# A change to a kernel

A Trainium2 kernel in raw Bass. Each change is traced through the code before it is run; then its result is given, and at the end why.

## The inputs

From the reference program:

~~~python
kernel_name = 'mk_dlrm_tower_d1_rec_e3d1f9'
~~~

The reference program's inputs, by name, type and shape:

~~~text
r_x: float32 [1024, 2048]
ids: int32 [1024, 4]
tbl_0: float32 [100000, 4]
tbl_1: float32 [10000, 4]
tbl_2: float32 [10000, 4]
tbl_3: float32 [1000000, 4]
W_top1: float32 [2560, 512]
b_top1: float32 [512]
W_top2: float32 [512, 256]
b_top2: float32 [256]
W_top3: float32 [256, 1]
L0_rec_er_W1: float32 [2048, 2048]
L0_rec_er_b1: float32 [2048]
L0_rec_er_g1: float32 [2048]
L0_rec_er_be1: float32 [2048]
L0_rec_er_W2: float32 [2048, 2048]
L0_rec_er_b2: float32 [2048]
L0_rec_ei_W1: float32 [2048, 2048]
L0_rec_ei_b1: float32 [2048]
L0_rec_ei_g1: float32 [2048]
L0_rec_ei_be1: float32 [2048]
L0_rec_ei_W2: float32 [2048, 2048]
L0_rec_ei_b2: float32 [2048]
L0_rec_Wq_r: float32 [512, 512]
L0_rec_bq_r: float32 [512]
L0_rec_Wq_i: float32 [512, 512]
L0_rec_bq_i: float32 [512]
L0_rec_Wk_r: float32 [512, 512]
L0_rec_bk_r: float32 [512]
L0_rec_Wk_i: float32 [512, 512]
L0_rec_bk_i: float32 [512]
L0_rec_Wv_r: float32 [512, 512]
L0_rec_bv_r: float32 [512]
L0_rec_Wv_i: float32 [512, 512]
L0_rec_bv_i: float32 [512]
L0_rec_Wo_r: float32 [512, 512]
L0_rec_bo_r: float32 [512]
L0_rec_Wo_i: float32 [512, 512]
L0_rec_bo_i: float32 [512]
L0_rec_int_Wr: float32 [4, 512, 512]
L0_rec_int_Wi: float32 [4, 512, 512]
L0_rec_meas_Mr: float32 [512, 512]
L0_rec_meas_Mi: float32 [512, 512]
L0_rec_post_W: float32 [512, 512]
L0_rec_post_b: float32 [512]
L0_rec_post_g: float32 [512]
L0_rec_post_be: float32 [512]
~~~

## The kernel

This version passes the check below. Parts that the changes do not touch are left out, as marked.

~~~python
from contextlib import ExitStack
import concourse.bass as bass
import numpy as np
from concourse import mybir
ALU = mybir.AluOpType
ACT = mybir.ActivationFunctionType
AX_X = mybir.AxisListType.X
F32 = mybir.dt.float32
F32R = mybir.dt.float32r
BF16 = mybir.dt.bfloat16
U32 = mybir.dt.uint32
P = 128
# ... lines 13 to 18 left out
D = 512
DT = D // P
N = 4
# ... lines 22 to 25 left out
MAG_EPS = 1e-8
# ... lines 27 to 34 left out
def encoder_stage(nc, xT, w_enc, enc_vec, b_top1, s_dram, t_dram):
# ... lines 36 to 45 left out
    with ExitStack() as ctx:
        def sb(name, shape, dt):
            return ctx.enter_context(nc.sbuf_tensor(name, shape, dt))
        def sem(name):
            return ctx.enter_context(nc.semaphore(name))
# ... lines 51 to 74 left out
        w_hi_made, w_lo_made, w_used = sem("w_hi_made"), sem("w_lo_made"), sem("w_used")
# ... lines 76 to 82 left out
        START_AT_ONE = [w_lo_made, w_used, summed, sq_summed, *stored]
        START_AT_TWO = [tile_out, gelu_made, hid_lo_made]
        mm_ps = ctx.enter_context(nc.psum_tensor("enc_mm", [P, 2, HB], F32))
# ... lines 86 to 92 left out
        def _(sp):
# ... lines 94 to 97 left out
            def load_chunk(tile, source, ch):
                if not isinstance(tile, int) or tile > 0:
                    sp.wait_ge(w_lo_made, 1 + (tile - 1) * CHUNKS + ch + 1)
# ... lines 101 to 120 left out
        def _(pool):
# ... lines 122 to 127 left out
            with pool.Fori(0, HALVES * HT + 1) as tile:
                for ch in range(CHUNKS):
                    pool.wait_ge(w_hi_made, tile * CHUNKS + ch + 1)
                    low_part(nc.gpsimd, w_lo[:, ch], w_raw[:, ch], w_hi[:, ch]).then_inc(w_lo_made, 1)
        @block.scalar
        def _(act):
            def high_of_chunk(tile, ch):
                act.wait_ge(w_in[ch], 16 * (tile + 1))
                if not isinstance(tile, int):
                    act.wait_ge(w_used, 1 + (tile - 1) * CHUNKS + ch + 1)
                nc.scalar.copy(w_hi[:, ch], w_raw[:, ch]).then_inc(w_hi_made, 1)
            def square(h, e, k):
# ... lines 140 to 142 left out
                nc.scalar.activation(norm[:, 0], pre[e][:, k, :], ACT.Square).then_inc(squared, 1)
# ... lines 144 to 200 left out
        def _(dve):
            dve.wait_ge(consts_set, 2)
            with dve.Fori(0, HALVES) as h:
# ... lines 204 to 206 left out
                for g in (L1_R, L1_I, L2_R):
# ... lines 208 to 211 left out
                    for part in range(2):
# ... lines 213 to 219 left out
                        with dve.Fori(part * IT // 2, (part + 1) * IT // 2) as it:
                            for j in range(2):
                                f = 2 * it + j
                                for second in range(2):
# ... lines 224 to 227 left out
                                    if part == 0:
# ... lines 229 to 232 left out
                                        nc.vector.tensor_tensor(acc2[:], acc2[:], norm[:, 0],
                                                                ALU.add).then_inc(sq_summed, 1)
# ... lines 235 to 242 left out
                                if g != L2_R:
# ... lines 244 to 247 left out
                                    nc.vector.tensor_tensor(acc[:], acc[:], pre[ENC[g]][:, f, :],
                                                            ALU.add).then_inc(summed, 1)
        @block.tensor
        def _(pe):
# ... lines 252 to 256 left out
            def product_tile(h, g, f, slot, first=False, mean=None):
                nth = h * HT + START[g] + f
                for ch in range(CHUNKS):
                    if g in (L2_R, L2_I):
                        pe.wait_ge(hid_lo_made, 2 + (2 * h + ENC[g]) * FT + (ch + 1) * CK)
                    pe.wait_ge(w_lo_made, 1 + CHUNKS * nth + ch + 1)
                    if ch == 0:
                        pe.wait_ge(tile_out, 2 + nth - 1)
                    for kk in range(CK):
# ... lines 266 to 268 left out
                        mm = mm3(nc, mm_ps[:, slot], (w_hi[:, ch, kk, :], w_lo[:, ch, kk, :]),
                                 (moving[g][0][:, k, :], moving[g][1][:, k, :]), k == 0, k == FT - 1)
                    mm.then_inc(w_used, 1)
# ... lines 272 to 286 left out
def attention_stage(nc, s_dram, w_qkv, b_qk, b_v, mask_dram, ident_dram, o_dram):
# ... lines 288 to 292 left out
    PIECES = 6
    PN = 2 * DT * P
    VF = HPP * HD
    SLOTS = 2 * DT
    PROJ, QKB, VB = 12, 8, 4
    NPROJ, NS, NAV = 3, 2, 2
    Q16 = PAIRS * G * 2
    LAST = PASSES * BT - 1
    with ExitStack() as ctx:
        def sb(name, shape, dt):
            return ctx.enter_context(nc.sbuf_tensor(name, shape, dt))
        def sem(name):
            return ctx.enter_context(nc.semaphore(name))
        w_hi, w_lo = sb("wq_hi", [P, PIECES, PN], F32R), sb("wq_lo", [P, PIECES, PN], F32R)
# ... lines 307 to 324 left out
        ident = sb("att_ident", [P, P], F32)
        eps = sb("mag_eps", [P, 1], F32)
        proj_ps = ctx.enter_context(nc.psum_tensor("proj_ps", [P, NPROJ, 512], F32))
        s_ps = ctx.enter_context(nc.psum_tensor("s_ps", [P, NS, 512], F32))
        tr_ps = ctx.enter_context(nc.psum_tensor("wt_ps", [P, 512], F32))
        av_ps = ctx.enter_context(nc.psum_tensor("av_ps", [P, NAV, 512], F32))
        consts_in, eps_set = sem("att_consts_in"), sem("att_eps_set")
        w_in = [sem("wq_in_0"), sem("wq_in_1")]
        w_hi_made, w_lo_made = sem("wq_hi_made"), sem("wq_lo_made")
# ... lines 334 to 346 left out
        def follows(k):
            return not isinstance(k, int) or k > 0
# ... lines 349 to 359 left out
        def _(sp):
            def load_w(p, i):
                if p == 0 and i >= 2:
                    sp.wait_ge(w_lo_made, i - 1)
                if p == 1 and i < 2:
                    sp.wait_ge(w_lo_made, PIECES - 1 + i)
                if p == 1 and i >= 2:
                    sp.wait_ge(w2_lo_made, i - 1)
                nth = p * PIECES + i
# ... lines 369 to 396 left out
            sp.dma_start(ident[:], ident_dram).then_inc(consts_in, 16)
            for i in range(2, PIECES):
# ... lines 399 to 420 left out
        def _(act):
# ... lines 422 to 507 left out
            act.wait_ge(eps_set, 1)
# ... lines 509 to 523 left out
        def _(pool):
            nc.gpsimd.memset(eps[:], MAG_EPS / HD).then_inc(eps_set, 1)
# ... lines 526 to 537 left out
            def split_w(i):
                pool.wait_ge(w_in[i % 2], 16 * (PIECES // 2 + i // 2 + 1))
# ... lines 540 to 558 left out
            for i in range(4, PIECES):
# ... lines 560 to 564 left out
        def _(dve):
            def low_of_w(i):
                dve.wait_ge(w_hi_made, i + 1)
                low_part(nc.vector, w_lo[:, i], w_stage[:, i % 2], w_hi[:, i]).then_inc(w_lo_made, 1)
# ... lines 569 to 572 left out
            def low_of_qk(k, i):
# ... lines 574 to 576 left out
                for h in range(2):
                    head = head_base + 2 * j + h
                    hi, lo = (qs[to, part, h] if is_q else kk[to, part, h, 0] for part in range(2))
                    ins = nc.vector.scalar_tensor_tensor(
                        lo.rearrange("p g x -> p (g x)"), proj_ps[h * HD:(h + 1) * HD, i % NPROJ],
                        bqk[to, 1 - is_q, head:head + 1], hi.rearrange("p g x -> p (g x)").bitcast(F32),
                        ALU.add, ALU.subtract)
# ... lines 584 to 599 left out
            def masked(k, j):
# ... lines 601 to 608 left out
                nc.vector.tensor_reduce(arai[:, j], prod[:].rearrange("p g (x b) -> p (g x) b", b=GB), AX_X,
                                        ALU.add).then_inc(reduced, 1)
# ... lines 611 to 614 left out
            def magnitude2(k):
# ... lines 616 to 619 left out
                nc.vector.tensor_tensor(mag[:], both[:, :, 0], both[:, :, 1], ALU.add).then_inc(sq_ready, 1)
# ... lines 621 to 625 left out
            def weights(k):
                dve.wait_ge(exp_made, k + 1)
                chained(k, 3, nc.vector.tensor_reduce(tot[:], mag[:], AX_X, ALU.add))
# ... lines 629 to 684 left out
        def _(pe):
# ... lines 686 to 689 left out
            def w_ready(k, i):
                if isinstance(k, int) and i % 2 == 0:
                    if k == 0:
                        pe.wait_ge(w_lo_made, piece_of(i) + 1)
                    if k == BT:
                        pe.wait_ge(w2_lo_made, piece_of(i) + 1)
            def project(k, i):
# ... lines 697 to 700 left out
                for dt in range(DT):
# ... lines 702 to 705 left out
                    mm = mm3(nc, proj_ps[:, i % NPROJ], (w_hi[:, piece, cols], w_lo[:, piece, cols]),
                             (s_hi[:, slot], s_lo[:, slot]), dt == 0, dt == DT - 1)
                mm.then_inc(proj_done, 1)
            def values(k, i):
# ... lines 710 to 713 left out
                for half in range(2):
                    g = 2 * gp + half
                    for dt in range(DT):
                        of = [t[:, ri * DT + dt, g * P:(g + 1) * P] for t in (s_hi, s_lo)]
                        cols = slice(dt * VF, (dt + 1) * VF)
                        mm = mm3(nc, proj_ps[:, i % NPROJ, half * VF:(half + 1) * VF], of,
                                 (w_hi[:, piece, cols], w_lo[:, piece, cols]), dt == 0, dt == DT - 1)
                mm.then_inc(proj_done, 1)
            def scores(k, j):
# ... lines 723 to 726 left out
                for g in range(G):
                    if follows(k) or j or g >= NS:
                        pe.wait_ge(s_masked, u * G + g - NS + 1)
                    for h in range(2):
                        mm = mm3(nc, s_ps[:, g % NS, h * 2 * P:(h + 1) * 2 * P],
                                 (qs[:, 0, h, g], qs[:, 1, h, g]), (kk[:, 0, h, :, g], kk[:, 1, h, :, g]), True, True)
                    mm.then_inc(s_done, 1)
            def turned(k, grp):
# ... lines 735 to 738 left out
                for q in range(4):
                    tr = nc.tensor.transpose(tr_ps[:, q * P:(q + 1) * P], wbd[:, 4 * grp + q], ident[:])
                tr.then_inc(tr_done, 1)
            def attend(k, h):
# ... lines 743 to 749 left out
                for g in range(G):
                    q = j * 2 * G + g * 2 + h % 2
                    mm = mm3(nc, av_ps[:, h % NAV, g * P:(g + 1) * P],
                             [t[:, g, h].rearrange("p r d -> p (r d)") for t in (v_hi, v_lo)],
                             (wt_hi[:, q], wt_lo[:, q]), True, True)
                mm.then_inc(av_done, 1)
# ... lines 756 to 790 left out
def mixing_stage(nc, o_dram, w_o, b_o, w_int, r_dram, ids, tables, idx, strength):
# ... lines 792 to 795 left out
    WO_BANKS, RI_BANKS = 3, 4
    RAW = 8
    RI = 3
    with ExitStack() as ctx:
        def sb(name, shape, dt):
            return ctx.enter_context(nc.sbuf_tensor(name, shape, dt))
        def sem(name):
            return ctx.enter_context(nc.semaphore(name))
# ... lines 804 to 811 left out
        wo_ps = ctx.enter_context(nc.psum_tensor("wo_ps", [P, WO_BANKS, COLS], F32))
        ri_ps = ctx.enter_context(nc.psum_tensor("ri_ps", [P, RI_BANKS, D], F32))
# ... lines 814 to 816 left out
        w_hi_made, w_lo_made = sem("mix_w_hi_made"), sem("mix_w_lo_made")
# ... lines 818 to 836 left out
        def _(sp):
            sp.dma_start(bo[:], b_o).then_inc(consts_in, 16)
            def load_o(pair, step, nth):
                for ri in range(2):
                    if not isinstance(nth, int) or nth > 0:
                        sp.wait_ge(ot_lo_made, ((nth - 1) * 2 + ri + 1) * DT)
                    for t in range(T):
                        for et in range(DT):
                            src = o_dram[step * T + t, ri, et * P:(et + 1) * P, pair * NP:(pair + 1) * NP]
                            to = o_raw[:, ri, et].rearrange("p (n t b) -> p t n b", n=NP, t=T)[:, t]
                            sp.dma_start(to, src).then_inc(o_in[ri], 16)
            def load_w(i):
                if i >= RAW:
                    sp.wait_ge(w_lo_made, i - RAW + 1)
# ... lines 851 to 855 left out
            with sp.Fori(1, STEPS) as step:
                load_o(0, step, step)
# ... lines 858 to 862 left out
            with sp.Fori(1, STEPS) as step:
                load_o(1, step, step + STEPS)
# ... lines 865 to 873 left out
        def _(pool):
            for i in range(TOTAL):
# ... lines 876 to 884 left out
                low_part(nc.gpsimd, w_piece(i)[1], w_raw[:, i % RAW], w_piece(i)[0]).then_inc(w_lo_made, 1)
            pool.wait_ge(gathered, 16 * BT * N)
        @block.scalar
        def _(act):
            act.wait_ge(consts_in, 16)
            def high_of_out(nth, part):
                ri, et = part // DT, part % DT
                act.wait_ge(o_in[ri], 16 * T * DT * (nth + 1))
                if not isinstance(nth, int) or nth > 0:
                    act.wait_ge(wo_done, nth * 2 * DT)
                nc.scalar.copy(ot_hi[:, ri, et], o_raw[:, ri, et]).then_inc(ot_hi_made, 1)
            def step_body(pair, step, pieces=(), following=True):
                nth = pair * STEPS + step
                for ri in range(2):
                    for dt in range(DT):
# ... lines 900 to 903 left out
                        if not isinstance(nth, int) or nth > 0:
# ... lines 905 to 907 left out
                for g in range(G):
# ... lines 909 to 914 left out
                    if not isinstance(nth, int) or nth * G + g >= 2:
# ... lines 916 to 922 left out
                    act.dma_start(r_dram[step * T + t, :, pair * NP + n], ri_out[:, slot]).then_inc(r_stored[slot], 16)
# ... lines 924 to 927 left out
            with act.Fori(1, STEPS) as step:
                step_body(0, step)
            step_body(1, 0, range(FIRST, TOTAL))
            with act.Fori(1, STEPS - 1) as step:
                step_body(1, step)
            step_body(1, STEPS - 1, following=False)
        @block.vector
        def _(dve):
# ... lines 936 to 940 left out
            def step_body(nth, following=True):
                for ri in range(2):
                    for dt in range(DT):
                        dve.wait_ge(at_hi_made, nth * 2 * DT + ri * DT + dt + 1)
                        nc.vector.scalar_tensor_tensor(at_lo[:, ri, dt], wo_ps[:, (ri * DT + dt) % WO_BANKS],
                                                       bo[:, ri, dt:dt + 1], at_hi[:, ri, dt].bitcast(F32),
                                                       ALU.add, ALU.subtract).then_inc(at_lo_made, 1)
# ... lines 948 to 962 left out
        def _(pe):
            def step_body(nth, pair, following=True):
                for ri in range(2):
                    for dt in range(DT):
                        i = nth * 2 * DT + ri * DT + dt
                        if not (isinstance(i, int) and i < WO_BANKS):
                            pe.wait_ge(at_lo_made, i - WO_BANKS + 1)
                        for et in range(DT):
                            if dt == 0:
                                pe.wait_ge(ot_lo_made, nth * 2 * DT + ri * DT + et + 1)
                                pe.wait_ge(w_lo_made, ri * DT + et + 1)
                            cols = slice(dt * P, (dt + 1) * P)
                            mm = mm3(nc, wo_ps[:, (ri * DT + dt) % WO_BANKS], (wo_hi[:, ri, et, cols], wo_lo[:, ri, et, cols]),
                                     (ot_hi[:, ri, et], ot_lo[:, ri, et]), et == 0, et == DT - 1)
                        mm.then_inc(wo_done, 1)
                pe.wait_ge(at_lo_made, (nth + 1) * 2 * DT)
                for g in range(G):
                    n = g // T
                    cols = slice(g * P, (g + 1) * P)
                    for q, terms in enumerate([[(0, 0)], [(1, 1)], [(0, 1), (1, 0)]]):
                        bank = (RI * g + q) % RI_BANKS
                        i = nth * G + g
                        if not (isinstance(nth, int) and RI * g + q < RI_BANKS):
# ... lines 986 to 988 left out
                        for x, (a, m) in enumerate(terms):
                            for dt in range(DT):
                                if g % T == 0:
                                    pe.wait_ge(w_lo_made, WO_PIECES + pair * WI_PIECES + (n * 2 + m) * DT + dt + 1)
                                mm = mm3(nc, ri_ps[:, bank], (at_hi[:, a, dt, cols], at_lo[:, a, dt, cols]),
                                         (wi_hi[:, n, m, dt], wi_lo[:, n, m, dt]),
                                         x == 0 and dt == 0, x == len(terms) - 1 and dt == DT - 1)
                        mm.then_inc(ri_done, 1)
            step_body(0, 0)
            with pe.Fori(1, STEPS) as step:
                step_body(step, 0)
            with pe.Fori(STEPS, 2 * STEPS - 1) as step:
                step_body(step, 1)
            step_body(2 * STEPS - 1, 1, following=False)
class Chain:
    def __init__(self, engine, semaphore, per_tile):
        self.engine, self.semaphore, self.per_tile, self.tile, self.n = engine, semaphore, per_tile, 0, 0
    def start(self, tile):
        self.tile, self.n = tile, 0
    def step(self, instruction):
        self.n += 1
        instruction.then_inc(self.semaphore, 1)
        self.engine.wait_ge(self.semaphore, self.tile * self.per_tile + self.n)
def top_stage(nc, r_dram, t_dram, strength, w_head, w_top2, head_rows, ident_dram, y_dram):
# ... lines 1013 to 1018 left out
    FACTORS = 3
    with ExitStack() as ctx:
        def sb(name, shape, dt):
            return ctx.enter_context(nc.sbuf_tensor(name, shape, dt))
        def sem(name):
            return ctx.enter_context(nc.semaphore(name))
# ... lines 1025 to 1029 left out
        ident = sb("top_ident", [P, P], F32)
        diag = sb("diag", [P, 2 * NP, P], F32)
        r = sb("states", [P, 2, N, 2, D], F32)
        sq = sb("sq", [P, 2, 2, D], F32)
        inv = sb("inv", [P, N, D], F32)
        zero = sb("zero", [P, N, D], BF16)
        zeros = sb("zeros", [P, 2, D], BF16)
        unit = sb("unit", [P, N, 2, D], F32)
        pair = sb("pair", [P, 2, D], F32)
        cos = sb("cos", [P, 2, D], F32)
        factor = sb("factor", [P, FACTORS, D], F32)
        wt = sb("wt", [P, N, D], F32)
        sup = sb("sup", [P, 2, D], F32)
        st_hi, st_lo = sb("st_hi", [P, 3, DT, P], F32R), sb("st_lo", [P, 3, DT, P], F32R)
        xt_hi, xt_lo = sb("xt_hi", [P, DT, P], F32R), sb("xt_lo", [P, DT, P], F32R)
        tx = sb("tx", [P, DT, P], F32)
        msq = sb("msq", [P, 2, D], F32)
        row = sb("row", [P, D], F32)
        neg_mean = sb("neg_mean", [P, 1], F32)
        ssq, rn, rs = sb("ssq", [P, 1], F32), sb("rn", [P, 1], F32), sb("rs", [P, 1], F32)
        eps_ln = sb("eps_ln", [P, 1], F32)
        tiny, one = sb("tiny", [P, 1], F32), sb("one", [P, 1], F32)
        y = sb("y_sb", [P, BT], F32)
        def bank(name):
            return ctx.enter_context(nc.psum_tensor(name, [P, D], F32))
        m_ps = [bank("mr_ps"), bank("mi_ps")]
        wt_ps = [bank(f"wt_ps_{j}") for j in range(N)]
        t_ps, layer_ps = bank("t_ps"), bank("layer_ps")
        ident_in, rows_in = sem("top_ident_in"), sem("rows_in")
        eps_set = sem("eps_set")
        w_in = [sem(f"top_w_in_{stage}") for stage in range(4)]
        w_hi_made, w_lo_made = sem("top_w_hi_made"), sem("top_w_lo_made")
        r_in, tx_in = [sem("r_in_0"), sem("r_in_1")], sem("tx_in")
        sq_made, abs2_made, zero_made, abs_made, inv_made = (
# ... lines 1064 to 1070 stand in the diff
        row_t, xt_hi_made, xt_lo_made = sem("row_t"), sem("xt_hi_made"), sem("xt_lo_made")
# ... lines 1072 to 1079 stand in the diff
        def w_piece(part, i):
            if i < WP:
                return (w_hi, w_lo)[part][:, i]
            return (w2_hi, w2_lo)[part][:].rearrange("p a n -> p (a n)")[:, (i - WP) * D:(i - WP + 1) * D]
        def w_stage(i):
            return (sup, msq)[i % STAGES // 2][:, i % 2]
        def some(tile, count):
            return not isinstance(tile, int) or count > 0
        def in_steps(engine, step):
            for s in range(4):
                step(s, s % 2, True, s >= 1, s >= 2, s >= 3)
            with engine.Fori(2, BT // 2) as k:
                for slot in range(2):
                    step(2 * k + slot, slot, True, True, True, True)
            for s in range(BT, BT + 3):
                step(s, s % 2, False, s < BT + 1, s < BT + 2, True)
        block = ctx.enter_context(nc.Block())
        @block.sync
        def _(sp):
            def load_r(i, slot):
                sp.dma_start(r[:, slot], r_dram[i]).then_inc(r_in[slot], 16)
            def load_tx(i):
                if some(i, i):
                    sp.wait_ge(top1_done, i)
                src = t_dram[:, :, bass.ds(i * P, P)].rearrange("t p b -> p t b")
                sp.dma_start(tx[:], src).then_inc(tx_in, 16)
            load_r(0, 0)
            sp.dma_start(ident[:], ident_dram).then_inc(ident_in, 16)
            load_r(1, 1)
            for i in range(PIECES):
                if i >= STAGES:
                    sp.wait_ge(w_lo_made, i - STAGES + 1)
                src = w_head[:, i] if i < WP else w_top2[:, 2 * (i - WP):2 * (i - WP) + 2].rearrange("p a n -> p (a n)")
                sp.dma_start(w_stage(i), src).then_inc(w_in[i % STAGES], 16)
            sp.dma_start(rows[:], head_rows.partition_broadcast(P)).then_inc(rows_in, 16)
            load_tx(0)
            sp.wait_ge(wz_made, N)
            load_r(2, 0)
            sp.wait_ge(wz_made, 2 * N)
            load_r(3, 1)
            with sp.Fori(2, BT // 2) as k:
                for slot in range(2):
                    i = 2 * k + slot
                    sp.wait_ge(wz_made, (i - 1) * N)
                    load_r(i, slot)
                    load_tx(i - 3)
            for i in range(BT - 3, BT):
                load_tx(i)
            sp.wait_ge(y_made, BT)
            sp.dma_start(y_dram, y[:]).then_inc(y_stored, 16)
            sp.wait_ge(y_stored, 16)
        @block.gpsimd
        def _(pool):
            nc.gpsimd.memset(eps_ln[:], LN_EPS).then_inc(eps_set, 1)
            nc.gpsimd.memset(tiny[:], TINY).then_inc(eps_set, 1)
# ... lines 1135 to 1144 stand in the diff
            def add_cosine(i, p):
                nth = i * NP + p
                if some(i, nth - FACTORS + 1):
                    pool.wait_ge(wt_added, nth - FACTORS + 1)
                pool.wait_ge(cos_made, nth + 1)
                nc.gpsimd.tensor_tensor(factor[:, p % FACTORS], zeros[:, p % 2], cos[:, p % 2],
                                        ALU.add).then_inc(factor_made, 1)
            def squares_sum(i, n):
                if some(i, i):
                    pool.wait_ge(unit_made, i * N)
                pool.wait_ge(sq_made, i * N + n + 1)
                nc.gpsimd.tensor_tensor(inv[:, n], sq[:, n % 2, 0], sq[:, n % 2, 1], ALU.add).then_inc(abs2_made, 1)
            def weighted(i, slot):
                for n in range(N):
                    pool.wait_ge(wt_made, i * N + n + 1)
                    pool.wait_ge(cos_made, (i + 1) * NP)
                    by = wt[:, n].unsqueeze(1).broadcast_to([P, 2, D])
                    nc.gpsimd.tensor_tensor(unit[:, n], r[:, slot, n], by, ALU.mult).then_inc(wz_made, 1)
            def step(s, slot, i, w, m, l):
                if w:
                    for n in range(N):
                        unit_vector(s - 1, 1 - slot, n)
                    for p in range(4):
                        add_cosine(s - 1, p)
                if i:
                    squares_sum(s, 0)
                    squares_sum(s, 1)
                if w:
                    for p in range(4, NP):
                        add_cosine(s - 1, p)
                if i:
                    squares_sum(s, 2)
                    squares_sum(s, 3)
                if w:
                    weighted(s - 1, 1 - slot)
            in_steps(pool, step)
        @block.scalar
        def _(act):
            def s_ij(i, a, b):
                return strength[:].rearrange("p t s -> p (t s)")[:, bass.ds(i * N * N + a * N + b, 1)]
            def high_of_w(pieces):
                for i in pieces:
                    act.wait_ge(w_in[i % STAGES], 16 * (i // STAGES + 1))
                    nc.scalar.copy(w_piece(0, i), w_stage(i)).then_inc(w_hi_made, 1)
            def squares(i, slot, n):
                if n == 0:
                    act.wait_ge(r_in[slot], 8 * (i - slot) + 16)
                if some(i, i * N + n - 1):
                    act.wait_ge(abs2_made, i * N + n - 1)
                nc.scalar.activation(sq[:, n % 2], r[:, slot, n], ACT.Square).then_inc(sq_made, 1)
            def root(i, n):
                act.wait_ge(abs2_made, i * N + n + 1)
                if n == 0 and some(i, i):
                    act.wait_ge(cos_made, i * NP)
                nc.scalar.activation(zero[:, n], inv[:, n], ACT.Relu, bias=one[:],
                                     scale=-1.0 / TINY).then_inc(zero_made, 1)
                nc.scalar.activation(inv[:, n], inv[:, n], ACT.Sqrt, bias=tiny[:]).then_inc(abs_made, 1)
            def diagonals(i):
                act.wait_ge(ident_in, 16)
                if some(i, i):
                    act.wait_ge(wt_added, i * NP)
                for p, (a, b) in enumerate(PAIRS):
                    nc.scalar.activation(diag[:, 2 * p], ident[:], ACT.Copy, scale=s_ij(i, a, b))
                    nc.scalar.activation(diag[:, 2 * p + 1], ident[:], ACT.Copy,
                                         scale=s_ij(i, b, a)).then_inc(diag_made, 1)
            def weights(i):
                act.wait_ge(wt_added, (i + 1) * NP)
                if some(i, i):
                    act.wait_ge(wz_made, i * N)
                for j in range(N):
# ... lines 1215 to 1225 stand in the diff
                for a, (part, scale) in enumerate([(0, 1.0), (1, 1.0), (1, -1.0)]):
                    act.wait_ge(sup_t, 2 * i + part + 1)
                    nc.scalar.activation(st_hi[:, a].rearrange("p t b -> p (t b)"), m_ps[part][:], ACT.Copy,
                                         scale=scale).then_inc(st_hi_made, 1)
            def measure_squares(i):
                for part in range(2):
                    act.wait_ge(measured, 2 * i + part + 1)
                    act.wait_ge(ssq_made, i + 1)
                    nc.scalar.activation(msq[:, part], m_ps[part][:], ACT.Square).then_inc(msq_made, 1)
            def amplitude(i):
                act.wait_ge(amp2_made, i + 1)
                act.wait_ge(rn_made, i + 1)
                nc.scalar.activation(msq[:, 0], msq[:, 0], ACT.Sqrt, scale=rn[:]).then_inc(amp_made, 1)
            def row_high(i, nth):
                act.wait_ge(row_t, 3 * i + nth + 1)
                if some(i, i + nth):
                    act.wait_ge((top2_done, post_done, top1_done)[nth], i if nth == 0 else i + 1)
                nc.scalar.copy(xt_hi[:].rearrange("p t b -> p (t b)"), t_ps[:]).then_inc(xt_hi_made, 1)
            def post_root(i):
                act.wait_ge(mean_made, i + 1)
                nc.scalar.activation(t_ps[:], row[:], ACT.Square, bias=neg_mean[:], accum_out=rs[:]).then_inc(var_made, 1)
                act.wait_ge(var_made, i + 1)
                nc.scalar.activation(rs[:], rs[:], ACT.Sqrt, bias=eps_ln[:], scale=1.0 / D).then_inc(std_made, 1)
            def post_gelu(i):
                act.wait_ge(ln_made, i + 1)
                nc.scalar.activation(row[:], row[:], ACT.Gelu).then_inc(z_made, 1)
            def top1_relu(i):
                act.wait_ge(top1_done, i + 1)
# ... lines 1254 to 1261 stand in the diff
                    high_of_w(range(PIECES // 2))
                if i:
                    squares(s, slot, 0)
                    squares(s, slot, 1)
                if l:
                    post_root(s - 3)
                    post_gelu(s - 3)
                    row_high(s - 3, 1)
                if i:
                    squares(s, slot, 2)
                    squares(s, slot, 3)
                if m:
                    measure_squares(s - 2)
                    amplitude(s - 2)
                if isinstance(s, int) and s == 1:
                    high_of_w(range(PIECES // 2, PIECES))
                if i:
                    root(s, 0)
                    root(s, 1)
                if w:
                    weights(s - 1)
                if l:
                    top1_relu(s - 3)
                    row_high(s - 3, 2)
                if i:
                    root(s, 2)
                    root(s, 3)
                if m:
                    row_high(s - 2, 0)
            act.wait_ge(eps_set, 3)
            in_steps(act, step)
# ... lines 1293 to 1299 stand in the diff
                for i in pieces:
                    dve.wait_ge(w_hi_made, i + 1)
                    low_part(nc.vector, w_piece(1, i), w_stage(i), w_piece(0, i)).then_inc(w_lo_made, 1)
            def reciprocal(i, n):
                dve.wait_ge(abs_made, i * N + n + 1)
                nc.vector.reciprocal(inv[:, n], inv[:, n]).then_inc(inv_made, 1)
            def cosine(i, p):
                if p == 0:
                    weigh.start(i)
                a, b = PAIRS[p]
                nth = i * NP + p
                if some(i, nth - 1):
                    dve.wait_ge(factor_made, nth - 1)
                if p == 0:
                    dve.wait_ge(zero_made, (i + 1) * N)
                nc.vector.tensor_tensor(zeros[:, p % 2], zero[:, a], zero[:, b], ALU.add)
                dve.wait_ge(unit_made, i * N + b + 1)
                if some(i, nth):
# ... lines 1318 to 1343 stand in the diff
                    dve.wait_ge(st_hi_made, 3 * i + (1 if a == 0 else 3))
                    lo, hi = (t[:, a].rearrange("p t b -> p (t b)") for t in (st_lo, st_hi))
                    if a < 2:
                        low_part(nc.vector, lo, m_ps[part][:], hi).then_inc(st_lo_made, 1)
                    else:
                        nc.vector.scalar_tensor_tensor(lo, m_ps[part][:], -1.0, hi.bitcast(F32),
                                                       ALU.mult, ALU.subtract).then_inc(st_lo_made, 1)
            def amplitude2(i):
                dve.wait_ge(msq_made, 2 * i + 2)
                nc.vector.tensor_tensor(msq[:, 0], msq[:, 0], msq[:, 1], ALU.add).then_inc(amp2_made, 1)
            def row_low(i, nth):
                dve.wait_ge(xt_hi_made, 3 * i + nth + 1)
                lo, hi = (t[:].rearrange("p t b -> p (t b)") for t in (xt_lo, xt_hi))
                low_part(nc.vector, lo, t_ps[:], hi).then_inc(xt_lo_made, 1)
            def post_stats(i):
                layers.start(i)
                dve.wait_ge(rows_in, 16)
                dve.wait_ge(post_done, i + 1)
                layers.step(nc.vector.scalar_tensor_tensor(row[:], layer_ps[:], 0.0, post_b, ALU.add, ALU.add,
                                                           accum_out=neg_mean[:]))
                nc.vector.tensor_scalar(neg_mean[:], neg_mean[:], -1.0 / D, None, ALU.mult).then_inc(mean_made, 1)
            def post_norm(i):
                dve.wait_ge(std_made, i + 1)
                layers.step(nc.vector.reciprocal(rs[:], rs[:]))
                layers.step(nc.vector.scalar_tensor_tensor(row[:], row[:], neg_mean[:, 0:1], post_g,
                                                           ALU.add, ALU.mult))
                nc.vector.scalar_tensor_tensor(row[:], row[:], rs[:, 0:1], post_be,
                                               ALU.mult, ALU.add).then_inc(ln_made, 1)
            def last_layer(i):
                dve.wait_ge(top2_done, i + 1)
                h2 = row[:, 0:D2]
                layers.step(nc.vector.tensor_tensor(h2, layer_ps[:, 0:D2], b_top2, ALU.add))
                nc.vector.scalar_tensor_tensor(h2, h2, 0.0, w_top3, ALU.max, ALU.mult,
# ... lines 1377 to 1386 stand in the diff
                if w:
                    cosine(s - 1, 2)
                    cosine(s - 1, 3)
                if l:
                    post_norm(s - 3)
                if isinstance(s, int) and s == 1:
                    low_of_w(range(PIECES // 2))
                if w:
                    cosine(s - 1, 4)
                    cosine(s - 1, 5)
                if l:
                    row_low(s - 3, 1)
                if isinstance(s, int) and s == 1:
                    low_of_w(range(PIECES // 2, PIECES))
                if m:
                    amplitude2(s - 2)
                if i:
                    reciprocal(s, 0)
# ... lines 1405 to 1426 stand in the diff
                    tr = nc.tensor.transpose(to[:, t * P:(t + 1) * P], of[:, t * P:(t + 1) * P], ident[:])
                return tr
            def product(out, of, first, start=True, stop=True, **more):
                for t in range(DT):
                    mm = mm3(nc, out, (of[0][:, t], of[1][:, t]), (w_hi[:, first + t], w_lo[:, first + t]),
                             start and t == 0, stop and t == DT - 1, **more)
                return mm
            def row_transposed(i, nth):
                pe.wait_ge((amp_made, z_made, h1_made)[nth], i + 1)
                if some(i, 3 * i + nth):
                    pe.wait_ge(xt_lo_made, 3 * i + nth)
                transposes(t_ps, msq[:, 0] if nth == 0 else row).then_inc(row_t, 1)
            def add_weights(i, p):
                pe.wait_ge(diag_made, i * NP + p + 1)
                if p == 0 and some(i, i):
                    pe.wait_ge(wt_made, i * N)
                pe.wait_ge(factor_made, i * NP + p + 1)
                a, b = PAIRS[p]
                for d, j in ((2 * p, b), (2 * p + 1, a)):
                    with_j = [q for q in range(NP) if j in PAIRS[q]]
                    mm = nc.tensor.matmul(wt_ps[j][:], diag[:, d], factor[:, p % FACTORS],
# ... lines 1448 to 1461 stand in the diff
                mm.then_inc(measured, 1)
            def post(i):
                pe.wait_ge(xt_lo_made, 3 * i + 1)
                if some(i, i):
                    pe.wait_ge(y_made, i)
                product(layer_ps[:], xt, POST).then_inc(post_done, 1)
            def top1(i):
                pe.wait_ge(xt_lo_made, 3 * i + 2)
                pe.wait_ge(mean_made, i + 1)
                product(layer_ps[:], xt, TOP1, skip_group_check=True)
                pe.wait_ge(tx_in, 16 * (i + 1))
                for t in range(DT):
                    mm = nc.tensor.matmul(layer_ps[:, t * P:(t + 1) * P], tx[:, t], ident[:],
                                          start=False, stop=True, skip_group_check=True)
                mm.then_inc(top1_done, 1)
            def top2(i):
                pe.wait_ge(xt_lo_made, 3 * i + 3)
                pe.wait_ge(h1_made, i + 1)
                for t in range(DT):
                    mm = mm3(nc, layer_ps[:, 0:D2], (xt[0][:, t], xt[1][:, t]), (w2_hi[:, t], w2_lo[:, t]),
                             t == 0, t == DT - 1)
# ... lines 1483 to 1489 stand in the diff
                if m:
                    measurement(s - 2, 1)
                if l:
                    row_transposed(s - 3, 1)
                if w:
                    add_weights(s - 1, 1)
                    add_weights(s - 1, 2)
                    add_weights(s - 1, 3)
                    add_weights(s - 1, 4)
                    add_weights(s - 1, 5)
                if l:
                    top1(s - 3)
                    row_transposed(s - 3, 2)
                    top2(s - 3)
# ... lines 1504 to 1509 stand in the diff
    s = nc.dram_tensor("s_both", (2, FT, P, B), F32).ap()
    x_top = nc.dram_tensor("x_top", (DT, P, B), F32).ap()
    attended = nc.dram_tensor("attended", (BT, 2, D, N, P), F32).ap()
    mixed = nc.dram_tensor("mixed", (BT, P, N, 2, D), F32).ap()
    encoder_stage(nc, xT, w_enc, enc_vec, b_top1, s, x_top)
    attention_stage(nc, s, w_qkv, b_qk, b_v, mask, ident, attended)
    with (nc.sbuf_tensor("idx", [P, BT, N], mybir.dt.int32) as idx,
          nc.sbuf_tensor("strength", [P, BT, N * N], F32) as strength):
        mixing_stage(nc, attended, w_o, b_o, w_int, mixed, ids, [tbl_0, tbl_1, tbl_2, tbl_3], idx, strength)
        top_stage(nc, mixed, x_top, strength, w_head, w_top2, head_rows, ident, y)
def _layouts(inputs):
    given = {name.replace("L0_rec_", ""): np.asarray(a) for name, a in inputs.items()}
    def encoder_chunks(w):
        return w.reshape(FT, P, 2, FT // 2, P).transpose(0, 2, 4, 3, 1).reshape(2 * FT, P, FT // 2, P)
    w_top1 = given["W_top1"]
    top_chunks = w_top1[D:].reshape(2, FT // 2, P, DT, P).transpose(3, 0, 2, 1, 4).reshape(2 * DT, P, FT // 2, P)
    pieces = []
    for half in range(2):
        for pair in range(2):
            rows = slice((2 * half + pair) * P, (2 * half + pair + 1) * P)
            for part in "ri":
                both = [given[f"W{q}_{part}"][rows].T.reshape(DT, P, P) for q in "qk"]
                pieces.append(np.stack(both, axis=2).transpose(1, 0, 2, 3).reshape(P, -1))
        for part in "ri":
            values = given[f"Wv_{part}"][half * D // 2:(half + 1) * D // 2].T.reshape(DT, P, D // 2)
            pieces.append(values.transpose(1, 0, 2).reshape(P, -1))
    int_w = np.stack([given["int_Wr"], given["int_Wi"]], axis=1).transpose(3, 0, 1, 2).reshape(DT, P, N, 2, D)
    return {
        "xT": given["r_x"].reshape(HALVES, HB, FT, P).transpose(0, 3, 2, 1),
        "w_enc": np.concatenate([encoder_chunks(given["er_W1"]), top_chunks, encoder_chunks(given["ei_W1"]),
                                 encoder_chunks(given["er_W2"]), encoder_chunks(given["ei_W2"])]),
        "enc_vec": np.stack([given[e + v].reshape(FT, P).T for v in ("_b1", "_g1", "_be1", "_b2")
# ... lines 1542 to 1552 left out
        "ident": np.eye(P, dtype=np.float32),
# ... lines 1554 to 1572 left out
~~~

## The check

Each version is built for the chip and then run in the instruction-level simulator with its race detector on. The run must end, and the outputs must be finite and agree with the reference within bounds. A version can fail by a data race, a semaphore race, a deadlock, NaN or inf, wrong values, a read of memory that it has not written, or a refusal by the build. The simulator fills memory that was never written with NaN and refuses most reads of bytes that still belong to an earlier tile.

## Change 1, to the kernel above

~~~diff
--- before.py
+++ after.py
@@ -1064,7 +1064,7 @@
             sem("sq_made"), sem("abs2_made"), sem("zero_made"), sem("abs_made"), sem("inv_made"))
         unit_made, cos_made, factor_made, wt_added = (
             sem("unit_made"), sem("cos_made"), sem("factor_made"), sem("wt_added"))
-        diag_made, wt_made, wz_made, sup_made = sem("diag_made"), sem("wt_made"), sem("wz_made"), sem("sup_made")
+        diag_made, wt_made, wz_made, sup_sq = sem("diag_made"), sem("wt_made"), sem("wz_made"), sem("sup_sq")
         ssq_made, rn_made = sem("ssq_made"), sem("rn_made")
         sup_t, st_hi_made, st_lo_made = sem("sup_t"), sem("st_hi_made"), sem("st_lo_made")
         measured, msq_made, amp2_made, amp_made = sem("measured"), sem("msq_made"), sem("amp2_made"), sem("amp_made")
@@ -1072,8 +1072,8 @@
         post_done, mean_made, var_made, std_made, ln_made, z_made = (
             sem("post_done"), sem("mean_made"), sem("var_made"), sem("top_std_made"), sem("ln_made"), sem("z_made"))
         top1_done, h1_made, top2_done, y_made = sem("top1_done"), sem("h1_made"), sem("top2_done"), sem("y_made")
-        weigh_steps, adding_steps, measure_steps, layer_steps = (
-            sem("weigh_steps"), sem("adding_steps"), sem("measure_steps"), sem("layer_steps"))
+        weigh_steps, measure_steps, layer_steps = (
+            sem("weigh_steps"), sem("measure_steps"), sem("layer_steps"))
         y_stored = sem("y_stored")
         PIECES = WP + 2
         STAGES = 4
@@ -1135,10 +1135,7 @@
             nc.gpsimd.memset(one[:], 1.0).then_inc(eps_set, 1)
             def unit_vector(i, slot, n):
                 if some(i, i):
-                    if n < 3:
-                        pool.wait_ge(adding_steps, 2 * i - (1 if n < 2 else 0))
-                    else:
-                        pool.wait_ge(sup_made, i)
+                    pool.wait_ge(sup_t, 2 * i)
                 pool.wait_ge(inv_made, i * N + n + 1)
                 by = inv[:, n].unsqueeze(1).broadcast_to([P, 2, D])
                 nc.gpsimd.tensor_tensor(unit[:, n], r[:, slot, n], by, ALU.mult).then_inc(unit_made, 1)
@@ -1215,11 +1212,13 @@
                     nc.scalar.activation(wt[:, j], wt_ps[j][:], ACT.Identity,
                                          bias=s_ij(i, j, j)).then_inc(wt_made, 1)
             def norm(i):
-                act.wait_ge(sup_made, i + 1)
                 if some(i, i):
                     act.wait_ge(row_t, 3 * i - 2)
-                nc.scalar.activation(msq[:].rearrange("p a n -> p (a n)"), sup[:].rearrange("p a n -> p (a n)"),
-                                     ACT.Square, accum_out=ssq[:]).then_inc(ssq_made, 1)
+                if isinstance(i, int) and i == 0:
+                    act.wait_ge(w_lo_made, PIECES)
+                for part in range(2):
+                    act.wait_ge(st_lo_made, 3 * i + (3 if part else 1))
+                    nc.scalar.activation(msq[:, part], m_ps[part][:], ACT.Square).then_inc(sup_sq, 1)
             def sup_high(i):
                 if some(i, i):
                     act.wait_ge(measured, 2 * i)
@@ -1254,8 +1253,8 @@
                 nc.scalar.activation(row[:], layer_ps[:], ACT.Relu).then_inc(h1_made, 1)
             def step(s, slot, i, w, m, l):
                 if m:
+                    sup_high(s - 2)
                     norm(s - 2)
-                    sup_high(s - 2)
                 if w:
                     diagonals(s - 1)
                 if isinstance(s, int) and s == 1:
@@ -1293,7 +1292,6 @@
         @block.vector
         def _(dve):
             weigh = Chain(dve, weigh_steps, NP)
-            adding = Chain(dve, adding_steps, 2)
             measure = Chain(dve, measure_steps, 1)
             layers = Chain(dve, layer_steps, 4)
             def low_of_w(pieces):
@@ -1318,26 +1316,12 @@
                     dve.wait_ge(cos_made, nth)
                 weigh.step(nc.vector.tensor_tensor(pair[:], unit[:, a], unit[:, b], ALU.mult))
                 nc.vector.tensor_tensor(cos[:, p % 2], pair[:, 0], pair[:, 1], ALU.add).then_inc(cos_made, 1)
-            def sum_states(i):
-                adding.start(i)
-                if isinstance(i, int) and i == 0:
-                    dve.wait_ge(w_lo_made, PIECES)
-                dve.wait_ge(wz_made, i * N + 2)
-                if some(i, i):
-                    dve.wait_ge(sup_t, 2 * i)
-                    dve.wait_ge(ssq_made, i)
-                adding.step(nc.vector.tensor_tensor(sup[:], unit[:, 0], unit[:, 1], ALU.add))
-            def sum_rest(i):
-                dve.wait_ge(wz_made, i * N + 3)
-                adding.step(nc.vector.tensor_tensor(sup[:], sup[:], unit[:, 2], ALU.add))
-                dve.wait_ge(wz_made, i * N + 4)
-                nc.vector.tensor_tensor(sup[:], sup[:], unit[:, 3], ALU.add).then_inc(sup_made, 1)
             def norm_inverse(i):
                 measure.start(i)
                 dve.wait_ge(ssq_made, i + 1)
                 if some(i, i):
                     dve.wait_ge(amp_made, i)
-                measure.step(nc.vector.tensor_scalar(rn[:], ssq[:], MAG_EPS, None, ALU.add))
+                measure.step(nc.vector.tensor_scalar(rn[:], m_ps[1][:, 0:1], MAG_EPS, None, ALU.add))
                 nc.vector.reciprocal(rn[:], rn[:]).then_inc(rn_made, 1)
             def sup_low(i):
                 for a, part in enumerate((0, 1, 1)):
@@ -1377,10 +1361,12 @@
                                                accum_out=y[:, bass.ds(i, 1)]).then_inc(y_made, 1)
             def step(s, slot, i, w, m, l):
                 if m:
-                    norm_inverse(s - 2)
                     sup_low(s - 2)
                 if w:
                     cosine(s - 1, 0)
+                if m:
+                    norm_inverse(s - 2)
+                if w:
                     cosine(s - 1, 1)
                 if l:
                     post_stats(s - 3)
@@ -1405,22 +1391,19 @@
                     reciprocal(s, 1)
                 if l:
                     row_low(s - 3, 2)
-                if w:
-                    sum_states(s - 1)
                 if i:
                     reciprocal(s, 2)
                 if l:
                     last_layer(s - 3)
                 if m:
                     row_low(s - 2, 0)
-                if w:
-                    sum_rest(s - 1)
                 if i:
                     reciprocal(s, 3)
             in_steps(dve, step)
         @block.tensor
         def _(pe):
             pe.wait_ge(ident_in, 16)
+            pe.wait_ge(eps_set, 3)
             xt = (xt_hi[:], xt_lo[:])
             def transposes(to, of):
                 for t in range(DT):
@@ -1448,14 +1431,31 @@
                                           start=p == with_j[0], stop=p == with_j[-1])
                 mm.then_inc(wt_added, 1)
             def sup_transposed(i):
-                pe.wait_ge(sup_made, i + 1)
+                pe.wait_ge(wz_made, (i + 1) * N)
                 if some(i, i):
                     pe.wait_ge(msq_made, 2 * i)
                 for part in range(2):
-                    transposes(m_ps[part], sup[:, part]).then_inc(sup_t, 1)
+                    for t in range(DT):
+                        for n in range(N):
+                            mm = nc.tensor.matmul(m_ps[part][:, t * P:(t + 1) * P],
+                                                  unit[:, n, part, t * P:(t + 1) * P], ident[:],
+                                                  start=n == 0, stop=n == N - 1)
+                    mm.then_inc(sup_t, 1)
+            def norm_sum(i):
+                pe.wait_ge(sup_sq, 2 * i + 2)
+                pe.wait_ge(st_lo_made, 3 * i + 3)
+                for part in range(2):
+                    for t in range(DT):
+                        mm = nc.tensor.matmul(m_ps[1][:, 0:1], msq[:, part, t * P:(t + 1) * P], one[:],
+                                              start=part == 0 and t == 0, stop=part == 1 and t == DT - 1)
+                mm.then_inc(ssq_made, 1)
             def measurement(i, part):
                 pe.wait_ge(w_lo_made, PIECES)
                 pe.wait_ge(st_lo_made, 3 * i + 3)
+                if part == 0:
+                    pe.wait_ge(sup_sq, 2 * i + 1)
+                else:
+                    pe.wait_ge(rn_made, i + 1)
                 terms = (((0, MEAS_R), (2, MEAS_I)), ((0, MEAS_I), (1, MEAS_R)))[part]
                 for x, (a, first) in enumerate(terms):
                     mm = product(m_ps[part][:], (st_hi[:, a], st_lo[:, a]), first, start=x == 0, stop=x == 1)
@@ -1483,7 +1483,7 @@
                 mm.then_inc(top2_done, 1)
             def step(s, slot, i, w, m, l):
                 if m:
-                    sup_transposed(s - 2)
+                    norm_sum(s - 2)
                     measurement(s - 2, 0)
                 if w:
                     add_weights(s - 1, 0)
@@ -1504,6 +1504,8 @@
                 if m:
                     row_transposed(s - 2, 0)
                     post(s - 2)
+                if w:
+                    sup_transposed(s - 1)
             in_steps(pe, step)
 def recurrent_tower(nc, xT, w_enc, enc_vec, b_top1, w_qkv, b_qk, b_v, mask, w_o, b_o, w_int, ident, w_head,
                     w_top2, head_rows, ids, tbl_0, tbl_1, tbl_2, tbl_3, y):
~~~

### Trace

1. The hunks in order.
 - Semaphores: `sup_made` becomes `sup_sq`; `adding_steps` goes.
 - Pool `unit_vector`: one wait on `sup_t` replaces the waits on `adding_steps` and `sup_made`.
 - ACT `norm`: squares `m_ps[part]` into `msq[:, part]`, increments `sup_sq`, and waits on `w_lo_made` and `st_lo_made`. In `step`, `sup_high` now precedes `norm`.
 - DVE: the `adding` chain, `sum_states` and `sum_rest` go. `norm_inverse` reads `m_ps[1][:, 0:1]` and moves behind `cosine(s-1, 0)`.
 - PE: waits `eps_set` 3. `sup_transposed` sums four `unit` planes by matmul with `ident` and moves to the end of step i+1. `norm_sum` is new. `measurement` gains waits.

2. Arithmetic of `sup_transposed`. The stationary operand `unit[:, n, part, t*P:(t+1)*P]` is [b, d] and `ident` is the moving operand, so the output is [d, b]. Four n accumulate with `start=n == 0`, giving the transposed sum over states, as the removed additions and transposes did. Operands are F32 in SBUF and the output is F32 in PSUM, 128 columns. By the Trainium skill's PSUM page, `first_mm` clears bits and not data across the bank. Each t group is finished before the next t starts and nothing returns to an old group, so clearing its bits loses nothing.

3. Arithmetic of `norm_sum`. `msq[:, part, t*P:(t+1)*P]` is [d, b] and `one` is [P, 1], so `m_ps[1][b, 0]` sums squares over d. Two parts and four t make eight matmuls in one group, start on the first and stop on the last. That is the old `ssq`, one value per batch row. `one` is written by the memset with `eps_set`; PE waits 3, covering all of `eps_ln`, `tiny` and `one`.

4. Does `unit` survive until PE has read it, and is it complete? PE waits `wz_made` (i+1)*N: 4 for i=0, all four products of `weighted(0)`. The next overwrite is `unit_vector(i+1)`, which waits `sup_t` 2*(i+1). For i=0 that is 2, both parts of tile 0 with the increment on the last matmul. DVE no longer reads `unit` after `weighted`; its cosine reads are closed by `cos_made` (i+1)*NP in `weighted`.

5. Are the `m_ps` banks free when PE writes tile i at the end of step i+1? `msq_made` 2*i means both squares of tile i-1 have read the banks. The new DVE read of column 0 for tile i-1 precedes `rn_made` i, awaited by `measurement(i-1, 1)`, earlier on PE. Chain `measure.step` makes DVE wait for that read before the reciprocal that carries `rn_made`. No reader is left over.

6. Within tile 0, who touches each bank together? ACT `sup_high` reads bank 0 after `sup_t` 1 while PE may fill bank 1. DVE reads bank 0 after `st_hi_made` 1 while ACT reads bank 1. DVE reads bank 1 only after `st_hi_made` 3. ACT `norm` part 0 waits `st_lo_made` 1, so DVE has left bank 0; part 1 waits `st_lo_made` 3, so DVE has left bank 1. `norm_sum` waits `sup_sq` 2 and `st_lo_made` 3 before writing bank 1. `measurement(0, 0)` writes bank 0 while DVE reads bank 1. `measurement(0, 1)` waits `rn_made` 1. No two engines share a bank at once; a middle tile i=5 has the same order with 10+1, 15+3 and 12.

7. Hazards on `msq`. `norm(i)` overwrites both halves after `row_t` 3*i-2; for i=1 that is 1, the transpose of tile 0's amplitude. That transpose waited on `amp_made`, which follows `amplitude2`, so both halves have been consumed. Later `measure_squares` overwrites `msq` while `norm_sum` might still read it: `act.wait_ge(ssq_made, i + 1)` closes this. For tile 0 `msq` is also weight staging; `w_lo_made` PIECES says DVE is finished with every stage. `sup` is now only staging, so losing its old wait exposes nothing.

8. Other removed waits. DVE's wait on `ssq_made` guarded `sup` against ACT's old norm, and no such read remains. DVE's wait on `sup_t` guarded `sup` against PE, likewise gone. `st_hi` and `st_lo` reuse is still held by `measured` 2*i in `sup_high` and the following `st_hi_made`. `rn` reuse keeps `amp_made` i.

9. Can the order lock? Step 1: PE does `add_weights(0, ...)`, then `sup_transposed(0)` waits `wz_made` 4. Pool reaches `weighted(0)` after `wt_made` from ACT `weights(0)`, and that needs `wt_added`, earlier on PE. Step 2: ACT `sup_high(0)`, DVE `sup_low(0)`, ACT `norm(0)`, PE `norm_sum(0)` form a line. `w_lo_made` PIECES comes from step 1 on DVE, and the high halves from step 1 on ACT.

10. Next on PE at step 2: `add_weights(1, 0)` needs DVE `cosine(1, 0)`, which needs `unit_vector(1)`, released by `sup_t` 2 from step 1. DVE then does `norm_inverse(0)`, with `ssq_made` 1 already earlier on PE. Then `measurement(0, 1)` proceeds, and `add_weights(1, 1..5)` follow it; `cosine(1, 1)` and its `factor` need only earlier items up to `add_weights(1, 0)`. No cycle appears.

11. A middle step s: `norm(s-2)` waits `row_t` 3*(s-3)+1, on PE in step s-1 before its `sup_transposed(s-2)`. PE's `post(s-2)` at the end of step s needs `xt_lo_made`, from DVE `row_low(s-2, 0)`, which depends on ACT's end of step s and Pool squares of step s. None depends on `sup_transposed(s-1)`. Pool's step s+1 alone needs it.

12. The tail: s=BT has w, so `sup_transposed(BT-1)` runs. s=BT+1 runs `sup_high`, `norm`, `norm_sum`, `norm_inverse` and both measurements; DVE's split `if m` handles w being false. At s=BT+2 only l remains. No wait lacks its increment.

13. Semaphores: `sup_sq` is raised by ACT only, `ssq_made` and `sup_t` by PE only, each in program order. The count of semaphores falls by one. `ssq` stays allocated but unused. The DVE read of PSUM is a single tensor input of F32. `PAIRS` and the head of `sup_low` stand in omitted lines and are unchanged by the diff.

14. Weighing: the riskiest new access is DVE's read of `m_ps[1][:, 0:1]` between two PE writers. `dve.wait_ge(ssq_made, i + 1)` closes it in front and `pe.wait_ge(rn_made, i + 1)` behind. The second riskiest is the late hold of `unit`, closed by `pool.wait_ge(sup_t, 2 * i)`. No fault was found; the forecast is a pass.

Verdict before the run: it passes the check (chance of passing: 88 in 100).

### Result

The version passed the check.

## Why change 1 passed

A near version failed with a data race:

~~~text
PsumBankConflict: PSUM bank conflict (core 0): Activation READ(mr_ps) and the earlier DVE READ(mr_ps) both use PSUM bank 0, partitions 0-31, and nothing orders them: the earlier instruction is DVE instruction #1329 and engine Activation is only synchronized with DVE instructions through #1324.
Prior Instruction I-12862 : DVE TensorTensor wait:S[st_hi_made]>=1 out=[dt.float32r@st_lo_set:[[1536, 128], [1, 512]]] in=[dt.float32@mr_ps_set:[[512, 128], [1, 512]], dt.float32@st_hi_set:[[1536, 128], [1, 512]]] op=AluOpType.subtract  update:S[st_lo_made]++1
[cut]
~~~

From that version to this one:

~~~diff
--- before.py
+++ after.py
@@ -1218,5 +1218,5 @@
                     act.wait_ge(w_lo_made, PIECES)
                 for part in range(2):
-                    act.wait_ge(sup_t, 2 * i + part + 1)
+                    act.wait_ge(st_lo_made, 3 * i + (3 if part else 1))
                     nc.scalar.activation(msq[:, part], m_ps[part][:], ACT.Square).then_inc(sup_sq, 1)
             def sup_high(i):
~~~

The place most easily broken is ACT's second read of the `m_ps` banks. `sup_high` reads both, then `norm` squares them, while DVE's `sup_low` reads the same banks to make `st_lo`.

In the near version `norm` waited on `sup_t`, a PE increment that `sup_high` had already waited for, so nothing held `norm` behind DVE's reads of these banks. Its message names DVE I-12862 reading `mr_ps` after `st_hi_made` >= 1 and writing `st_lo`: that is `low_part` for a=0. Activation was ordered after DVE only through #1324, and this read was #1329. The unnamed Activation read is likely `norm` with part 0.

This version waits on `3 * i + (3 if part else 1)`. For i=0, `st_lo_made` 1 puts part 0 after DVE's one read of bank 0, and 3 puts part 1 after both reads of bank 1. DVE alone increments it, so the counts cannot be met early.

The deciding rule is in the message and also in the Trainium skill's PSUM page: two engines may not use one bank and quadrant at once, reads against reads included. A chip run of this version is not run.

The trace in hindsight. The forecast was right. Step 6 decided it: `st_lo_made` 1 and 3 put `norm` behind DVE's reads, which the near version's message confirms as the weak spot; step 14 ranked another access riskier.

Step 11 is false in "Pool's step s+1 alone needs it": ACT's `sup_high(s-1)` in step s+1 also waits on `sup_t`, to 2*(s-1)+part+1. PE issues `sup_transposed(s-1)` in step s, so no cycle follows.

Step 13 is false in "the head of `sup_low` stand in omitted lines": the diff prints `def sup_low(i):` and its `enumerate((0, 1, 1))` as context. Only `PAIRS` rested on unprinted lines. The pass settles the deadlock doubts of steps 9 to 12 in the simulator.

To carry over. When an ACT read of a PSUM bank and quadrant is moved or added behind a DVE read of that bank and quadrant, check that its wait, or an earlier one on ACT, counts an increment carried by that DVE read, by a later DVE compute instruction or by a later DVE drain, or an increment of another engine that had itself waited for such a DVE increment, since a wait on the PE increment that both readers wait for does not order the two readers.
